# A change to a kernel

A Trainium2 kernel in raw Bass. Each change is traced through the code before it is run; then its result is given, and at the end why.

## The inputs

From the reference program:

~~~python
kernel_name = 'mk_xattn_ffn_d1_seqx_r4_e438a9'
~~~

The reference program's inputs, by name, type and shape:

~~~text
x: float32 [8, 512, 256]
ctx_1024: float32 [8, 512, 256]
L0_xattn_Wq: float32 [256, 256]
L0_xattn_bq: float32 [256]
L0_xattn_Wk: float32 [256, 256]
L0_xattn_bk: float32 [256]
L0_xattn_Wv: float32 [256, 256]
L0_xattn_bv: float32 [256]
L0_xattn_gamma: float32 [256]
L0_xattn_beta: float32 [256]
L0_ffn_gate_w: float32 [8, 256]
L0_ffn_expert_w: float32 [8, 256, 256]
~~~

## The kernel

This version passes the check below. Parts that the changes do not touch are left out, as marked.

~~~python
from contextlib import ExitStack
import concourse.bass as bass
from concourse import mybir
P = 128
F32 = mybir.dt.float32
F32R = mybir.dt.float32r
BF16 = mybir.dt.bfloat16
ALU = mybir.AluOpType
ACT = mybir.ActivationFunctionType
AX_X = mybir.AxisListType.X
H = 16
EPS = 1e-5
Q_BLOCKS = (1, 0, 1, 0, 0, 2)
K_BLOCKS = (0, 1, 1, 0, 2, 0)
Q_STORED = (1, 0, 2)
K_STORED = (2, 0, 1, 0)
Q_PAIRS = (0, 0, 1)
K_PAIRS = (1, 2, 0)
NBLK = len(Q_BLOCKS)
def xattn_ffn_kernel(nc: bass.Bass, x, ctxT, WqT, bq, WkT, bk, WvT, bv, gamma, beta, gateT, expertT, identity_in, out):
    B, S, D = x.shape
    DH = D // H
    TT = S // P
    KC = D // P
    E = gateT.shape[1]
    HG = 4
    NG = H // HG
    GALL = B * NG
    HH = H // KC
    ROWS = NBLK * DH
    SROWS = ROWS + 3
    NT = B * TT
    LOADS = 16
    with ExitStack() as ctx:
        def sb(name, shape, dt=F32):
            return ctx.enter_context(nc.sbuf_tensor(name, shape, dt))
        def sem(name):
            return ctx.enter_context(nc.semaphore(name))
        identity = sb("identity", [P, P])
        w_offset = nc.sbuf_base + (-nc.sbuf_base) % 32
        weights = sb("weights", [P, 3, KC, D])
        wk, wv, wq = [weights[:, i] for i in range(3)]
        bias_q = sb("bias_q", [P, KC])
        bias_k = sb("bias_k", [P, KC])
        bias_v = sb("bias_v", [P, D])
        gamma_bc = sb("gamma_bc", [P, D])
        beta_bc = sb("beta_bc", [P, D])
        tiny = sb("tiny", [P, 1])
        zeros = sb("zeros", [P, 32])
        eps = sb("eps", [P, 1])
        rank_weight = sb("rank_weight", [P, E])
        normed = sb("normed", [P, NT, D])
        NE = E * D + E
        v_offset = nc.sbuf_base + (-nc.sbuf_base) % 32
        v_flat = sb("v_all", [P, 2 * KC * NE])
        v_all = v_flat[:, 0:B * TT * D].rearrange("p (b t d) -> p b t d", b=B, t=TT)
        experts = v_flat[:, 0:KC * NE].rearrange("p (c n) -> p c n", c=KC)
        experts_hi = sb("experts_hi", [P, KC, NE], F32R)
        experts_lo = nc.alloc_sbuf_tensor_at("experts_lo", [P, KC, NE], F32R,
                                             offset=v_offset + 4 * KC * NE)
        xfT_hi = sb("xfT_hi", [P, 2, KC, P], F32R)
        xfT_lo = sb("xfT_lo", [P, 2, KC, P], F32R)
        work_offset = nc.sbuf_base + (-nc.sbuf_base) % 32
        work = sb("work", [P, 16384])
        q_op = sb("q_op", [P, H, S], BF16)
        k_op = sb("k_op", [P, H, S], BF16)
        v_aug = sb("v_aug", [P, 2, TT, HG, 2 * DH])
        zT = sb("zT", [P, 2, S])
        zt = sb("zt", [P, 2, DH, 2 * DH])
        z_sb = sb("z_sb", [P, 2, DH, DH])
        row_max = sb("row_max", [P, 2, 32])
        maxT = sb("maxT", [P, 2, 32])
        shift = sb("shift", [P, 2, 32])
        recip = sb("recip", [P, 2, DH])
        shift_parts = sb("shift_parts", [P, 2, 3, 32], BF16)
        shift_rest = sb("shift_rest", [P, 2, 32])
        bn = sb("bn", [P, 2, TT, 6])
        mv = sb("mv", [P, 2, TT, 2])
        std = sb("std", [P, 2, TT])
        rstd = sb("rstd", [P, 2, TT])
        ps = ctx.enter_context(nc.psum_tensor("ps", [P, 8, 512], F32))
        off = [0]
        def take(n):
            off[0] += n
            return work[:, off[0] - n:off[0]]
        x_in = [take(TT * D).rearrange("p (t d) -> p t d", t=TT) for _ in range(2)]
        ctx_in = [take(KC * S).rearrange("p (c s) -> p c s", c=KC) for _ in range(2)]
        def over_work(name, shape):
            n = shape[0] * shape[1]
            take(n)
            return nc.alloc_sbuf_tensor_at(name, [P] + shape, F32R, offset=work_offset + 4 * (off[0] - n))[:, :, :]
        xnT_hi = over_work("xnT_hi", [KC, S])
        xnT_lo = over_work("xnT_lo", [KC, S])
        wk_hi, wv_hi = [t[:, :, :, :].rearrange("p j c s -> p (j c s)").rearrange("p (c o) -> p c o", c=KC) for t in (xfT_hi, xfT_lo)]
        wq_hi = over_work("wq_hi", [KC, D])
        xn = [take(TT * D).rearrange("p (t d) -> p t d", t=TT),
# ... lines 97 to 101 left out
            "p (i j c s) -> p i j c s", i=2, j=2, c=KC)
        ctx_hi = [ctx_halves[:, 0, j] for j in range(2)]
        ctx_lo = [ctx_halves[:, 1, j] for j in range(2)]
        off[0] = 8192
        parts = [take(2 * 3 * KC * S // 2).bitcast(BF16).rearrange("p (q a m s) -> p q a m s", q=2, a=3, m=KC)
                 for _ in range(2)]
        rest = take(2 * KC * S).rearrange("p (q m s) -> p q m s", q=2, m=KC)
        probs = work[:, :].rearrange("p (g h k q) -> p g h k q", g=2, h=HG, k=TT)
        q_free, k_free = [t[:, 0:2 * HG, :].rearrange("p h s -> p (h s)").bitcast(F32) for t in (q_op, k_op)]
        x_res = [q_free[:, i * D:(i + 1) * D] for i in (0, 1)]
        u = [q_free[:, i * D:(i + 1) * D] for i in (2, 3)]
        x1 = [q_free[:, i * D:(i + 1) * D] for i in (4, 5)]
        xf = [q_free[:, i * D:(i + 1) * D] for i in (6, 7)]
        even = [k_free[:, i * D:(i + 1) * D] for i in (0, 1)]
        odd = [k_free[:, i * D:(i + 1) * D] for i in (2, 3)]
        result = [k_free[:, i * D:(i + 1) * D] for i in (4, 5)]
        smalls = k_free[:, 6 * D:7 * D]
        scaled = [work[:, i * D:(i + 2) * D].rearrange("p (e d) -> p e d", e=2) for i in (0, 2)]
        best = smalls[:, 0:1]
        tied = smalls[:, 8:8 + E]
        first = smalls[:, 16:17]
        chosen = [smalls[:, i:i + E] for i in (24, 32)]
        op_scr = nc.dram_tensor("op_scr", [B, 2, KC, len(K_STORED) * DH, HH * S], BF16, kind="Internal").ap()
        sh_scr = nc.dram_tensor("sh_scr", [2, 3, P, 32], BF16, kind="Internal").ap()
        x_b = x.rearrange("b (t p) d -> b p t d", p=P)
        ctxT_b = ctxT.rearrange("b (c p) s -> b p c s", p=P)
        x_t = x.rearrange("b (t p) d -> (b t) p d", p=P)
        out_t = out.rearrange("b (t p) d -> (b t) p d", p=P)
        wk_in = sem("wk_in")
        wv_in = sem("wv_in")
        wq_in = sem("wq_in")
        identity_loaded = sem("identity_loaded")
        bias_k_in = sem("bias_k_in")
        bias_q_in = sem("bias_q_in")
        bias_v_in = sem("bias_v_in")
        affine_in = sem("affine_in")
        w_high = sem("w_high")
        w_low = sem("w_low")
        consts_set = sem("consts_set")
        ones_set = sem("ones_set")
        x_loaded = [sem(f"x_loaded{j}") for j in range(2)]
        ctx_loaded = [sem(f"ctx_loaded{j}") for j in range(2)]
        ctx_high = sem("ctx_high")
        ctx_low = sem("ctx_low")
        var_done = sem("var_done")
        stats_step = sem("stats_step")
        std_done = sem("std_done")
        rstd_done = sem("rstd_done")
        xn_done = sem("xn_done")
        xn_kept = sem("xn_kept")
        xT_ready = sem("xT_ready")
        xnT_high = sem("xnT_high")
        xnT_low = sem("xnT_low")
        k_ready = sem("k_ready")
# ... lines 156 to 163 left out
        STORES = (len(Q_STORED) * LOADS, len(K_STORED) * LOADS)
        op_loaded = [sem(f"op_loaded{g}") for g in range(NG)]
        OP_LOADS = (len(Q_PAIRS) + len(K_PAIRS)) * LOADS
# ... lines 167 to 184 left out
        y_done = sem("y_done")
        experts_in = sem("experts_in")
        x_res_in = [sem(f"x_res_in{j}") for j in range(2)]
        experts_cut = sem("experts_cut")
        experts_ready = sem("experts_ready")
        e_stats = sem("e_stats")
        e_var = sem("e_var")
        e_std = sem("e_std")
        e_rstd = sem("e_rstd")
        u_done = sem("u_done")
        u_gamma = sem("u_gamma")
        u_beta = sem("u_beta")
        x1_done = sem("x1_done")
        xf_done = sem("xf_done")
        even_set = sem("even_set")
        xfT_ready = sem("xfT_ready")
        xfT_high = sem("xfT_high")
        xfT_low = sem("xfT_low")
        gate_ready = sem("gate_ready")
        best_done = sem("best_done")
        expert_ready = sem("expert_ready")
        mix_done = sem("mix_done")
        scaled_done = sem("scaled_done")
        sum_done = sem("sum_done")
        out_stored = [sem(f"out_stored{j}") for j in range(2)]
        EARLY = 3
        MIX = E - 2
        block = ctx.enter_context(nc.Block())
        def carry_wait_dve():
            nc.vector.memset(tiny[:, 0:1], 0.0)
        known = lambda v: isinstance(v, int)
        ST_BANKS = (0, 1, 7)
        ST_BATCH = NG * HG * TT
        def st_bank(n):
            return ps[:, ST_BANKS[n % 3], :]
        def st_before(n):
            return n - 2 if n >= 3 else max(m for m in range(-ST_BATCH, 0) if (m + ST_BATCH) % 3 == n % 3) + 1
        def mx_bank(G, n):
            if known(G) and G == 0:
                first = 2 if n == 0 or n % 2 else 0
            else:
                first = 4 - 2 * (n % 2)
            return ps[:, first:first + 2, :]
        ZT_BANK = 6
        def for_batches(eng, body):
            body(0)
            with eng.Fori(1, B - 1) as b:
                body(b)
            body(B - 1)
        @block.sync
        def _(sp):
            def load_x(n, j):
                sp.dma_start(x_in[j], x_b[n]).then_inc(x_loaded[j], LOADS)
            def load_ctx(n, j):
                sp.dma_start(ctx_in[j], ctxT_b[n]).then_inc(ctx_loaded[j], LOADS)
            def over_rows(vector):
                return vector.rearrange("(a d) -> a d", a=1).broadcast_to([P, D])
            sp.dma_start(wk, WkT.rearrange("(c p) o -> p c o", p=P)).then_inc(wk_in, LOADS)
            load_ctx(0, 0)
            load_x(0, 0)
            sp.dma_start(identity[:, :], identity_in).then_inc(identity_loaded, LOADS)
            sp.dma_start(bias_k[:, :], bk).then_inc(bias_k_in, LOADS)
            sp.dma_start(wv, WvT.rearrange("(c p) o -> p c o", p=P)).then_inc(wv_in, LOADS)
            sp.dma_start(bias_v[:, :], over_rows(bv)).then_inc(bias_v_in, LOADS)
            sp.dma_start(wq, WqT.rearrange("(c p) o -> p c o", p=P)).then_inc(wq_in, LOADS)
            sp.dma_start(bias_q[:, :], bq).then_inc(bias_q_in, LOADS)
            load_ctx(1, 1)
            load_x(1, 1)
            sp.dma_start(gamma_bc[:, :], over_rows(gamma)).then_inc(affine_in, LOADS)
            sp.dma_start(beta_bc[:, :], over_rows(beta)).then_inc(affine_in, LOADS)
            def store_parts(n, j, side):
                sp.wait_ge(lo_done[side], n + 1)
                sp.wait_ge(mid_done[side], n + 1)
                for i, part in reversed(list(enumerate((Q_STORED, K_STORED)[side]))):
                    sp.dma_start(op_scr[n, side, :, DH * i:DH * (i + 1), :].rearrange("m r (h s) -> (r h) m s", s=S),
                                 parts[j][:, side, part, :, :]).then_inc(op_stored[side][j], LOADS)
            def phase1(p):
                for j in range(2):
                    n = 2 * p + j
                    if not (known(n) and n + 2 >= B):
                        sp.wait_ge(ctx_high, n + 1)
                        sp.wait_ge(ctx_low, n + 1)
                        load_ctx(n + 2, j)
                        sp.wait_ge(xn_done, n + 1)
                        load_x(n + 2, j)
                    if not (known(n) and n == 0):
# ... lines 271 to 274 left out
            def load_op(b, g):
                m, h0 = g * HG // HH, g * HG % HH
                for side, dst, pairs in ((0, q_op, Q_PAIRS), (1, k_op, K_PAIRS)):
                    for i, start in enumerate(pairs):
                        sp.dma_start(dst[2 * DH * i:2 * DH * (i + 1), HG * g:HG * (g + 1), :],
                                     op_scr[b, side, m, DH * start:DH * (start + 2), h0 * S:(h0 + HG) * S].rearrange(
                                         "r (h s) -> r h s", s=S)).then_inc(op_loaded[g], LOADS)
# ... lines 282 to 290 left out
                                     sh_scr[g % 2, part:part + 1].rearrange("x (a c) r -> x c a r", a=4)[:, 0:HG * TT, :, :]
                                     ).then_inc(sh_loaded[g % 2], LOADS)
            phase1(0)
            with sp.Fori(1, B // 2 - 1) as p:
                phase1(p)
            for side in range(2):
                sp.wait_ge(op_stored[side][0], STORES[side])
            load_op(0, 0)
            phase1(B // 2 - 1)
            load_shift(0, 0, True)
            store_parts(B - 1, 1, 0)
            for j in range(2):
                for side in range(2):
                    sp.wait_ge(op_stored[side][j], STORES[side] * (B // 2))
            def phase2(b):
                if known(b) and b == B - 1:
                    sp.wait_ge(v_aug_done, NG * (B - 1))
                    sp.dma_start(experts[:, :, 0:E * D], expertT.rearrange("(c p) n -> p c n", p=P)).then_inc(experts_in, LOADS)
                    sp.dma_start(experts[:, :, E * D:NE], gateT.rearrange("(c p) e -> p c e", p=P)).then_inc(experts_in, LOADS)
                for g in range(NG):
                    G = NG * b + g
                    if not (known(G) and G + 3 >= GALL):
                        if not (known(G) and G == 0):
                            sp.wait_ge(st_ready, HG * TT * G)
                        load_op(b + (g + 3) // NG, (g + 3) % NG)
                    if not (known(G) and G + 1 >= GALL):
                        load_shift(G + 1, (g + 1) % NG, True)
            for_batches(sp, phase2)
            sp.wait_ge(st_ready, HG * TT * (GALL - 2))
            for j in range(2):
                sp.dma_start(x_res[j], x_t[j]).then_inc(x_res_in[j], LOADS)
            for j in range(2):
                sp.wait_ge(x1_done, j + 1)
                sp.dma_start(x_res[j], x_t[2 + j]).then_inc(x_res_in[j], LOADS)
            def phase3(pair, last):
                for j in range(2):
                    T = 2 * pair + j
                    if not last:
                        sp.wait_ge(x1_done, T + 3)
                        sp.dma_start(x_res[j], x_t[T + 4]).then_inc(x_res_in[j], LOADS)
                    sp.wait_ge(sum_done, 3 * (T + 1))
                    sp.dma_start(out_t[T], result[j]).then_inc(out_stored[j], LOADS)
# ... lines 333 to 339 left out
        def _(pool):
            nc.gpsimd.memset(eps[:, :], EPS).then_inc(consts_set, 1)
            nc.gpsimd.memset(zeros[:, :], 0.0).then_inc(consts_set, 1)
            nc.gpsimd.memset(row_max[:, :, :], 0.0).then_inc(consts_set, 1)
# ... lines 344 to 347 left out
            def low_ctx(n, j, p):
                pool.wait_ge(ctx_loaded[j], LOADS * (p + 1))
                pool.wait_ge(ctx_high, n + 1)
                if not (known(n) and n < 2):
                    pool.wait_ge(v_ready, n - 1)
                nc.gpsimd.tensor_tensor(ctx_lo[j], ctx_in[j], ctx_hi[j].bitcast(F32), ALU.subtract).then_inc(ctx_low, 1)
            def low_shift(G, i):
                pool.wait_ge(sh_hi, G + 1)
                pool.wait_ge(shift_set, G + 1)
                nc.gpsimd.tensor_tensor(shift_rest[:, i, :], shift[:, i, :], shift_parts[:, i, 0, :],
                                        ALU.subtract).then_inc(sh_rest, 1)
                pool.wait_ge(sh_rest, G + 1)
                nc.gpsimd.tensor_tensor(shift_parts[:, i, 1, :], shift_rest[:, i, :], zeros[:, :], ALU.add).then_inc(sh_mid, 1)
                pool.wait_ge(sh_mid, G + 1)
                nc.gpsimd.tensor_tensor(shift_parts[:, i, 2, :], shift_rest[:, i, :], shift_parts[:, i, 1, :],
                                        ALU.subtract).then_inc(sh_lo, 1)
            def low_part(n, j, side):
                pool.wait_ge(mid_done[side], n + 1)
                pool.wait_ge(rest_done[side], KC * (n + 1))
                nc.gpsimd.tensor_tensor(parts[j][:, side, 2, :, :], rest[:, side, :, :], parts[j][:, side, 1, :, :],
                                        ALU.subtract).then_inc(lo_done[side], 1)
# ... lines 369 to 372 left out
            def phase1(p):
                for j in range(2):
                    n = 2 * p + j
                    if not (known(n) and n + 1 >= B):
                        low_ctx(n + 1, 1 - j, p + j)
                    if not (known(n) and n == 0):
                        low_part(n - 1, 1 - j, 0)
                    low_part(n, j, 1)
# ... lines 381 to 388 left out
            def add_z(G, tile, i):
                pool.wait_ge(recip_done, G + 1)
                nc.gpsimd.tensor_tensor(z_sb[:, i, :, :], zt[:, i, :, 0:DH],
                                        recip[:, i, :].rearrange("p (c a) -> p c a", a=1).broadcast_to([P, DH, DH]),
                                        ALU.mult).then_inc(z_done, 1)
                pool.wait_ge(z_done, G + 1)
                y = normed[:, tile, :].rearrange("p (c d) -> p c d", d=DH)
                nc.gpsimd.tensor_tensor(y, y, z_sb[:, i, :, :], ALU.add).then_inc(y_done, 1)
            def phase2(b):
                for g in range(NG):
                    G = NG * b + g
                    if not (known(G) and G < 2):
                        pool.wait_ge(pv_done, G - 1)
                    nc.gpsimd.tensor_copy(v_aug[:, g % 2, :, :, 0:DH],
                                          v_all[:, b, :, HG * DH * g:HG * DH * (g + 1)].rearrange("p t (h d) -> p t h d", d=DH)
                                          ).then_inc(v_aug_done, 1)
                    if not (known(G) and G + 1 >= GALL):
                        low_shift(G + 1, (g + 1) % 2)
                    if not (known(G) and G < 2):
                        add_z(G - 2, G - 2, g % 2)
            for_batches(pool, phase2)
            def start_sum(T, j):
                pool.wait_ge(xf_done, T + 1)
                if not (known(T) and T < 2):
                    pool.wait_ge(sum_done, 3 * (T - 1))
                nc.gpsimd.tensor_tensor(even[j], x1[j], xf[j], ALU.add).then_inc(even_set, 1)
            def make_x1(T, j, p):
                pool.wait_ge(u_done, T + 1)
                nc.gpsimd.tensor_tensor(u[j], u[j], gamma_bc[:, :], ALU.mult).then_inc(u_gamma, 1)
                pool.wait_ge(u_gamma, T + 1)
                nc.gpsimd.tensor_tensor(u[j], u[j], beta_bc[:, :], ALU.add).then_inc(u_beta, 1)
                pool.wait_ge(u_beta, T + 1)
                pool.wait_ge(x_res_in[j], LOADS * (p + 1))
                if not (known(T) and T < 2):
                    pool.wait_ge(xf_done, T - 1)
                nc.gpsimd.tensor_tensor(x1[j], u[j], x_res[j], ALU.add).then_inc(x1_done, 1)
            def finish_sum(T, j, p):
                pool.wait_ge(mix_done, MIX * (T + 1))
                nc.gpsimd.tensor_tensor(even[j], even[j], odd[j], ALU.add).then_inc(sum_done, 1)
                for e in range(2):
                    pool.wait_ge(scaled_done, 2 * T + e + 1)
                    pool.wait_ge(sum_done, 3 * T + e + 1)
                    if e == 1 and not (known(T) and T < 2):
                        pool.wait_ge(out_stored[j], LOADS * p)
                    nc.gpsimd.tensor_tensor((even, result)[e][j], even[j], scaled[j][:, e, :], ALU.add).then_inc(sum_done, 1)
# ... lines 434 to 438 left out
            def phase3(p):
                for j in range(2):
                    T = 2 * p + j
                    if not (known(T) and T + 1 >= NT):
                        start_sum(T + 1, 1 - j)
                    if not (known(T) and T + 3 >= NT):
                        make_x1(T + 3, 1 - j, p + 1 + j)
                    if known(T) and T == 0:
                        add_z(GALL - 1, GALL - 1, 1)
                    finish_sum(T, j, p)
# ... lines 449 to 454 left out
        def _(act):
            act.wait_ge(consts_set, 1)
            def take_std(n, j):
                act.wait_ge(var_done, n + 1)
                nc.scalar.activation(std[:, j, :], mv[:, j, :, 1], ACT.Sqrt, bias=eps[:, 0:1]).then_inc(std_done, 1)
            def high_parts(n, j, p, side, ready, bank, bias):
                act.wait_ge(ready, n + 1)
                if not (known(p) and p == 0):
                    act.wait_ge(op_stored[side][j], STORES[side] * p)
                for m in range(KC):
                    nc.scalar.activation(parts[j][:, side, 0, m, :], ps[:, bank + m, :], ACT.Identity,
                                         bias=bias[:, m:m + 1]).then_inc(hi_done[side], 1)
            def middle_part(n, j, side):
                act.wait_ge(rest_done[side], KC * (n + 1))
                nc.scalar.activation(parts[j][:, side, 1, :, :], rest[:, side, :, :], ACT.Copy).then_inc(mid_done[side], 1)
            def high_shift(G, i):
                act.wait_ge(maxT_ready, G + 1)
                if not (known(G) and G < 2):
                    act.wait_ge(sh_stored, LOADS * (G - 1))
                nc.scalar.activation(shift_parts[:, i, 0, :], maxT[:, i, :], ACT.Copy, scale=-1.0).then_inc(sh_hi, 1)
                nc.scalar.activation(shift[:, i, :], maxT[:, i, :], ACT.Copy, scale=-1.0).then_inc(shift_set, 1)
            def high_ctx(n, j, p):
                act.wait_ge(ctx_loaded[j], LOADS * (p + 1))
                if not (known(n) and n < 2):
                    act.wait_ge(v_ready, n - 1)
                nc.scalar.activation(ctx_hi[j], ctx_in[j], ACT.Copy).then_inc(ctx_high, 1)
            act.wait_ge(wk_in, LOADS)
            nc.scalar.activation(wk_hi, wk, ACT.Copy).then_inc(w_high, 1)
            high_ctx(0, 0, 0)
            take_std(0, 0)
            act.wait_ge(wv_in, LOADS)
            nc.scalar.activation(wv_hi, wv, ACT.Copy).then_inc(w_high, 1)
            act.wait_ge(wq_in, LOADS)
            nc.scalar.activation(wq_hi, wq, ACT.Copy).then_inc(w_high, 1)
            act.wait_ge(bias_k_in, LOADS)
            act.wait_ge(bias_q_in, LOADS)
            def phase1(p):
                for j in range(2):
                    n = 2 * p + j
                    last = known(n) and n == B - 1
                    if not last:
                        high_ctx(n + 1, 1 - j, p + j)
                    high_parts(n, j, p, 1, k_ready, 4, bias_k)
                    act.wait_ge(xT_ready, n + 1)
                    nc.scalar.activation(xnT_hi, ps[:, 0:KC, :], ACT.Copy).then_inc(xnT_high, 1)
                    if not last:
                        take_std(n + 1, 1 - j)
# ... lines 502 to 504 left out
                    act.wait_ge(xn_done, n + 1)
                    nc.scalar.activation(normed[:, bass.ds(TT * n, TT), :], xn[j], ACT.Copy).then_inc(xn_kept, 1)
                    high_parts(n, j, p, 0, q_ready, 4 if last else 2, bias_q)
            phase1(0)
# ... lines 509 to 513 left out
            def e_take_std(r, n=2):
                act.wait_ge(e_var, r + 1)
                if not (known(r) and r == 0):
                    act.wait_ge(e_rstd, r)
                nc.scalar.activation(std[:, 0, 0:n], mv[:, 0, 0:n, 1], ACT.Sqrt, bias=eps[:, 0:1]).then_inc(e_std, 1)
            def take_zT(G, i):
                act.wait_ge(pv_done, G + 1)
                if not (known(G) and G < 2):
                    act.wait_ge(zt_done, G - 1)
                elif G == 0:
                    act.wait_ge(xn_kept, B)
                nc.scalar.activation(zT[:, i, :], ps[:, ZT_BANK, :], ACT.Copy).then_inc(zT_done, 1)
            def phase2(b):
                for g in range(NG):
                    G = NG * b + g
                    for h in range(HG):
                        for kt in range(TT):
                            n = HG * TT * G + TT * h + kt
                            act.wait_ge(st_ready, n + 1)
                            if h == 0 and kt == 0 and known(G) and G == 1:
                                for side in range(2):
                                    for j in range(2):
                                        act.wait_ge(op_stored[side][j], STORES[side] * (B // 2))
                            if h == 0 and kt == 0 and not (known(G) and G < 2):
                                act.wait_ge(pv_done, G - 1)
                            nc.scalar.activation(probs[:, g % 2, h, kt, :], st_bank(TT * (HG * g + h) + kt), ACT.Exp).then_inc(exp_done, 1)
                            if h == 1 and kt == 0 and not (known(G) and G + 1 >= GALL):
                                high_shift(G + 1, (g + 1) % 2)
                    if not (known(G) and G < 1):
                        take_zT(G - 1, (g + 1) % 2)
                    if known(G) and G == GALL - 3:
                        e_take_std(0, EARLY)
            for_batches(act, phase2)
            def take_xfT(T, j):
                act.wait_ge(xfT_ready, T + 1)
                if not (known(T) and T < 2):
                    act.wait_ge(expert_ready, (E // 2) * (T - 1))
                nc.scalar.activation(xfT_hi[:, j, :, :], ps[:, 4, 0:D].rearrange("p (c s) -> p c s", c=KC), ACT.Copy).then_inc(xfT_high, 1)
            def scale_last(T, j):
                act.wait_ge(best_done, 4 * (T + 1))
                if not (known(T) and T < 2):
                    act.wait_ge(sum_done, 3 * (T - 1))
                act.wait_ge(expert_ready, (E // 2) * (T + 1))
                for e in range(2):
                    nc.scalar.activation(scaled[j][:, e, :], ps[:, E // 2 - 1, e * D:(e + 1) * D], ACT.Copy,
                                         scale=chosen[j][:, MIX + e:MIX + e + 1]).then_inc(scaled_done, 1)
            e_take_std(1)
            take_xfT(0, 0)
            take_zT(GALL - 1, 1)
            def phase3(p):
                for j in range(2):
                    T = 2 * p + j
                    if not (known(T) and T + 1 >= NT):
                        e_take_std(T + 2)
                        take_xfT(T + 1, 1 - j)
                    scale_last(T, j)
            phase3(0)
            with act.Fori(1, NT // 2 - 1) as p:
                phase3(p)
            phase3(NT // 2 - 1)
        @block.vector
        def _(dve):
            def batch_stats(n, j, p):
                dve.wait_ge(x_loaded[j], LOADS * (p + 1))
                for t in range(TT):
                    nc.vector.bn_stats(bn[:, j, t, :], x_in[j][:, t, :]).then_inc(stats_step, 1)
                dve.wait_ge(stats_step, TT * (n + 1))
                carry_wait_dve()
                for t in range(TT):
                    ins = nc.vector.bn_aggr(mv[:, j, t, :], bn[:, j, t, :])
                ins.then_inc(var_done, 1)
            def norm_batch(n, j):
                dve.wait_ge(std_done, n + 1)
                nc.vector.reciprocal(rstd[:, j, :], std[:, j, :]).then_inc(rstd_done, 1)
                dve.wait_ge(rstd_done, n + 1)
                dve.wait_ge(var_done, n + 1)
                if not (known(n) and n < 2):
                    dve.wait_ge(xT_ready, n - 1)
                    dve.wait_ge(xn_kept, n - 1)
                for t in range(TT):
                    ins = nc.vector.tensor_scalar(xn[j][:, t, :], x_in[j][:, t, :], mv[:, j, t, 0:1], rstd[:, j, t:t + 1],
                                                  ALU.subtract, ALU.mult)
                ins.then_inc(xn_done, 1)
            def take_rest(n, j, side, bank, bias):
                if not (known(n) and n == 0):
                    dve.wait_ge(lo_done[side], n)
                    dve.wait_ge(mid_done[side], n)
                for m in range(KC):
                    dve.wait_ge(hi_done[side], KC * n + m + 1)
                    nc.vector.scalar_tensor_tensor(rest[:, side, m, :], ps[:, bank + m, :], bias[:, m:m + 1],
                                                   parts[j][:, side, 0, m, :], ALU.add, ALU.subtract).then_inc(rest_done[side], 1)
            def row_maxima(G, i, unit):
                dve.wait_ge(scores_ready, 2 * HG * G + unit + 1)
                nc.vector.reduce_max(row_max[:, i, 2 * unit:2 * unit + 2], mx_bank(G, unit), AX_X).then_inc(max_done, 1)
            def transpose_max(G, i):
                dve.wait_ge(max_done, 2 * HG * (G + 1))
                if not (known(G) and G < 2):
                    dve.wait_ge(shift_set, G - 1)
                nc.vector.transpose(maxT[:, i, :], row_max[:, i, :]).then_inc(maxT_ready, 1)
            def low_weight(i, w, w_hi, w_lo):
                dve.wait_ge(w_high, i + 1)
                nc.vector.tensor_tensor(w_lo, w, w_hi.bitcast(F32), ALU.subtract).then_inc(w_low, 1)
# ... lines 616 to 626 left out
            def phase1(p):
                for j in range(2):
                    n = 2 * p + j
                    last = known(n) and n == B - 1
                    def first_max(*units):
                        if last:
                            for unit in units:
                                row_maxima(0, 0, unit)
# ... lines 635 to 643 left out
                    dve.wait_ge(xnT_high, n + 1)
                    nc.vector.tensor_tensor(xnT_lo, ps[:, 0:KC, :], xnT_hi.bitcast(F32), ALU.subtract).then_inc(xnT_low, 1)
                    first_max(1)
                    if not last:
                        norm_batch(n + 1, 1 - j)
                    dve.wait_ge(v_ready, n + 1)
                    for i in range(2):
                        ins = nc.vector.tensor_tensor(v_all[:, n, 2 * i:2 * i + 2, :],
                                                      ps[:, 6 + i, :].rearrange("p (t d) -> p t d", t=2),
                                                      bias_v[:, :].rearrange("p (a d) -> p a d", a=1).broadcast_to([P, 2, D]), ALU.add)
                    ins.then_inc(v_done, 1)
                    first_max(2, 3, 4)
                    if last:
# ... lines 657 to 663 left out
            def token_major(G, i):
                dve.wait_ge(zT_done, G + 1)
                if not (known(G) and G < 2):
                    dve.wait_ge(z_done, G - 1)
                nc.vector.transpose(zt[:, i, :, :], zT[:, i, :].rearrange("p (a c) -> p c a", c=DH)).then_inc(zt_done, 1)
                dve.wait_ge(zt_done, G + 1)
                nc.vector.reciprocal(recip[:, i, :], zt[:, i, :, DH]).then_inc(recip_done, 1)
# ... lines 671 to 673 left out
            def gather_stats(slots, count):
                dve.wait_ge(e_stats, count)
                carry_wait_dve()
                for i in slots:
                    ins = nc.vector.bn_aggr(mv[:, 0, i, :], bn[:, 0, i, :])
                ins.then_inc(e_var, 1)
            def invert_std(r, n):
                dve.wait_ge(e_std, r + 1)
                nc.vector.reciprocal(rstd[:, 0, 0:n], std[:, 0, 0:n]).then_inc(e_rstd, 1)
            def apply_norm(i, T, j, slot):
                if i == 0:
                    if not (known(T) and T < 2):
                        dve.wait_ge(x1_done, T - 1)
                elif not (known(T) and T < 2):
                    dve.wait_ge(even_set, T - 1)
                    dve.wait_ge(xfT_ready, T - 1)
                nc.vector.tensor_scalar((u, xf)[i][j], source[i](T, j), mv[:, 0, slot, 0:1], rstd[:, 0, slot:slot + 1],
                                        ALU.subtract, ALU.mult).then_inc((u_done, xf_done)[i], 1)
# ... lines 692 to 703 left out
                    apply_norm(i, *t, i)
            def phase2(b):
                for g in range(NG):
                    G = NG * b + g
                    for unit in range(2 * HG):
                        if not (known(G) and G + 2 >= GALL):
                            row_maxima(G + 2, g % 2, unit)
                        if unit == 0 and not (known(G) and G + 1 >= GALL):
                            transpose_max(G + 1, (g + 1) % 2)
                        if unit == 2 and not (known(G) and G < 2):
                            token_major(G - 2, g % 2)
                    if known(G) and G == GALL - 4:
                        dve.wait_ge(y_done, EARLY)
                        for T in range(EARLY):
                            nc.vector.bn_stats(bn[:, 0, T, :], normed[:, T, :]).then_inc(e_stats, 1)
                        gather_stats(range(EARLY), EARLY)
                    if known(G) and G == GALL - 2:
                        dve.wait_ge(experts_in, 2 * LOADS)
                        nc.vector.tensor_copy(experts_hi[:, :, :], experts).then_inc(experts_cut, 1)
                        invert_std(0, EARLY)
                        dve.wait_ge(e_rstd, 1)
                        dve.wait_ge(st_ready, HG * TT * (GALL - 2))
                        apply_norm(0, 0, 0, 0)
                        apply_norm(0, 1, 1, 1)
            for_batches(dve, phase2)
            dve.wait_ge(experts_cut, 1)
            dve.wait_ge(v_aug_done, GALL)
            nc.vector.tensor_tensor(experts_lo[:, :, :], experts, experts_hi[:, :, :].bitcast(F32), ALU.subtract).then_inc(experts_ready, 1)
            def choose(T, j, step):
                score = ps[:, 5, D - E:D]
                if step == 0:
                    dve.wait_ge(gate_ready, T + 1)
                    nc.vector.reduce_max(best, score, AX_X).then_inc(best_done, 1)
                elif step == 1:
                    dve.wait_ge(best_done, 4 * T + 1)
                    nc.vector.scalar_tensor_tensor(tied, score, best, rank_weight[:, :], ALU.is_equal, ALU.mult).then_inc(best_done, 1)
                elif step == 2:
                    dve.wait_ge(best_done, 4 * T + 2)
                    nc.vector.reduce_max(first, tied, AX_X).then_inc(best_done, 1)
                else:
                    if not (known(T) and T < 2):
                        dve.wait_ge(scaled_done, 2 * (T - 1))
                    dve.wait_ge(best_done, 4 * T + 3)
                    nc.vector.tensor_scalar(chosen[j], rank_weight[:, :], first, None, ALU.is_equal).then_inc(best_done, 1)
            def mix(T, j, e):
                if e == 0:
                    dve.wait_ge(best_done, 4 * T + 4)
                    dve.wait_ge(even_set, T + 1)
                if e % 2 == 0:
                    dve.wait_ge(expert_ready, (E // 2) * T + e // 2 + 1)
                if e >= 2:
                    dve.wait_ge(mix_done, MIX * T + e - 1)
                out_e = ps[:, e // 2, (e % 2) * D:(e % 2 + 1) * D]
                if e == 1:
                    if not (known(T) and T < 2):
                        dve.wait_ge(sum_done, 3 * (T - 1))
                    nc.vector.tensor_scalar(odd[j], out_e, chosen[j][:, e:e + 1], None, ALU.mult).then_inc(mix_done, 1)
                else:
                    total = (even, odd)[e % 2][j]
                    nc.vector.scalar_tensor_tensor(total, out_e, chosen[j][:, e:e + 1], total, ALU.mult, ALU.add).then_inc(mix_done, 1)
            def low_xfT(T, j):
                dve.wait_ge(xfT_high, T + 1)
                if not (known(T) and T < 2):
                    dve.wait_ge(expert_ready, (E // 2) * (T - 1))
                nc.vector.tensor_tensor(xfT_lo[:, j, :, :], ps[:, 4, 0:D].rearrange("p (c s) -> p c s", c=KC),
                                        xfT_hi[:, j, :, :].bitcast(F32), ALU.subtract).then_inc(xfT_low, 1)
            apply_norm(0, 2, 0, 2)
            dve.wait_ge(x1_done, 1)
            nc.vector.bn_stats(bn[:, 0, 1, :], x1[0]).then_inc(e_stats, 1)
            gather_stats([1], EARLY + 1)
            token_major(GALL - 2, 0)
            invert_std(1, 2)
            dve.wait_ge(e_rstd, 2)
            dve.wait_ge(e_var, 2)
            apply_norm(1, 0, 0, 1)
            low_xfT(0, 0)
            dve.wait_ge(y_done, GALL - 4)
            def phase3(p):
                for j in range(2):
                    T = 2 * p + j
                    def early():
                        choose(T, j, 0)
                        choose(T, j, 1)
                    def middle():
                        choose(T, j, 2)
                        choose(T, j, 3)
                    def late():
                        mix(T, j, 0)
                        mix(T, j, 1)
# ... lines 793 to 812 left out
            phase3(NT // 2 - 1)
        @block.tensor
        def _(pe):
            def thirds(dst, pairs):
                for n, (l, r) in enumerate(pairs):
                    ins = nc.tensor.matmul(dst, l, r, start=(n == 0), stop=(n == len(pairs) - 1))
                return ins
            batch_of = {}
            def G_batch(G):
                return G // NG if known(G) else batch_of["b"]
            def G_pair(G):
                return G // 2 + 1 if known(G) else 2 * batch_of["b"] + batch_of["g"] // 2 + 1
            def score_unit(G, g, h, half):
                for qt in (2 * half, 2 * half + 1):
                    score(G, g, h, qt)
            def score(G, g, h, qt):
                unit = 2 * h + qt // 2
                if qt % 2 == 0:
# ... lines 831 to 842 left out
                hd = HG * g + h
                ins = nc.tensor.matmul(mx_bank(G, unit)[:, qt % 2, :], q_op[0:ROWS, hd, qt * P:(qt + 1) * P], k_op[0:ROWS, hd, :],
                                       start=True, stop=True)
                if qt % 2:
                    ins.then_inc(scores_ready, 1)
            def phase1(p):
                for j in range(2):
# ... lines 850 to 852 left out
                    def first_max(*units):
                        if last:
                            for unit in units:
                                score_unit(0, 0, unit // 2, unit % 2)
# ... lines 857 to 863 left out
                    for m in range(KC):
                        cols = slice(m * P, (m + 1) * P)
                        ins = thirds(ps[:, 4 + m, :], [(w[:, c, cols], t[:, c, :]) for c in range(KC) for w, t in (
                            (wk_hi, ctx_hi[j]), (wk_lo, ctx_hi[j]), (wk_hi, ctx_lo[j]))])
                    ins.then_inc(k_ready, 1)
                    first_max(0)
                    if first:
# ... lines 871 to 874 left out
                    for t in range(TT):
                        for c in range(KC):
                            ins = nc.tensor.transpose(ps[:, c, t * P:(t + 1) * P], xn[j][:, t, c * P:(c + 1) * P], identity[:, :])
                    ins.then_inc(xT_ready, 1)
                    if first:
                        pe.wait_ge(w_low, 2)
# ... lines 881 to 883 left out
                    for t in range(TT):
                        rows = slice(t * P, (t + 1) * P)
                        ins = thirds(ps[:, 6 + t // 2, (t % 2) * D:(t % 2 + 1) * D], [(x[:, c, rows], w[:, c, :]) for c in range(KC) for x, w in (
                            (ctx_hi[j], wv_hi), (ctx_lo[j], wv_hi), (ctx_hi[j], wv_lo))])
                    ins.then_inc(v_ready, 1)
                    first_max(1, 2, 3)
                    if first:
# ... lines 891 to 898 left out
                    for m in range(KC):
                        cols = slice(m * P, (m + 1) * P)
                        ins = thirds(ps[:, (4 if last else 2) + m, :], [(w[:, c, cols], t[:, c, :]) for c in range(KC) for w, t in (
                            (wq_hi, xnT_hi), (wq_lo, xnT_hi), (wq_hi, xnT_lo))])
                    ins.then_inc(q_ready, 1)
                    first_max(*range(4, 2 * HG))
            phase1(0)
# ... lines 906 to 912 left out
            def shifted(G, g, h, kt):
                n = TT * (HG * g + h) + kt
                if h == 0 and kt == 0:
                    pe.wait_ge(sh_loaded[g % 2], 3 * LOADS * G_pair(G))
                if not (known(G) and TT * HG * G + TT * h + kt < 3):
                    pe.wait_ge(exp_done, ST_BATCH * G_batch(G) + st_before(n))
                hd = HG * g + h
                nc.tensor.matmul(st_bank(n), k_op[0:SROWS, hd, kt * P:(kt + 1) * P], q_op[0:SROWS, hd, :],
                                 start=True, stop=True).then_inc(st_ready, 1)
            def attend(G, i, kt):
                if kt == 0:
                    pe.wait_ge(v_aug_done, G + 1)
                    if not (known(G) and G == 0):
                        pe.wait_ge(zT_done, G)
                pe.wait_ge(exp_done, HG * TT * G + (HG - 1) * TT + kt + 1)
                for h in range(HG):
                    ins = nc.tensor.matmul(ps[2 * DH * h:2 * DH * (h + 1), ZT_BANK, :], v_aug[:, i, kt, h, :],
                                           probs[:, i, h, kt, :], start=(kt == 0), stop=(kt == TT - 1),
                                           tile_position=(0, 2 * DH * h))
                if kt == TT - 1:
                    ins.then_inc(pv_done, 1)
            for h in range(HG):
                for half in range(2):
                    score_unit(1, 1, h, half)
            def phase2(b):
                for g in range(NG):
                    G = NG * b + g
                    def mx(h, half, second):
                        if not (known(G) and G + 2 >= GALL):
                            batch_of["b"] = b + (g + 2) // NG
                            score(G + 2, (g + 2) % NG, h, 2 * half + second)
                    def st(h, kt):
                        batch_of["b"], batch_of["g"] = b, g
                        shifted(G, g, h, kt)
                    for h in range(HG):
                        st(h, 0)
                        mx(h, 0, 0)
                        st(h, 1)
                        mx(h, 0, 1)
                        st(h, 2)
                        if not (known(G) and G == 0):
                            attend(G - 1, (g + 1) % 2, h)
                        mx(h, 1, 0)
                        st(h, 3)
                        mx(h, 1, 1)
            for_batches(pe, phase2)
            def transpose_xf(T, j):
                pe.wait_ge(xf_done, T + 1)
                if not (known(T) and T == 0):
                    pe.wait_ge(xfT_low, T)
                for c in range(KC):
                    ins = nc.tensor.transpose(ps[:, 4, c * P:(c + 1) * P], xf[j][:, c * P:(c + 1) * P], identity[:, :])
                ins.then_inc(xfT_ready, 1)
            def halves(T, j, dst, cols):
                passes = [(l, r, c) for c in range(KC) for l, r in ((xfT_hi, experts_hi), (xfT_lo, experts_hi), (xfT_hi, experts_lo))]
                for n, (l, r, c) in enumerate(passes):
                    ins = nc.tensor.matmul(dst, l[:, j, c, :], r[:, c, cols], start=(n == 0), stop=(n == len(passes) - 1))
                return ins
            def gates(T, j):
                pe.wait_ge(xfT_high, T + 1)
                pe.wait_ge(xfT_low, T + 1)
                if not (known(T) and T == 0):
                    pe.wait_ge(best_done, 4 * T)
                halves(T, j, ps[:, 5, 0:D], slice(NE - D, NE)).then_inc(gate_ready, 1)
            def expert_pair(T, j, i):
                if not (known(T) and T == 0):
                    if i < MIX // 2:
                        pe.wait_ge(mix_done, MIX * (T - 1) + 2 * i + 2)
                    else:
                        pe.wait_ge(scaled_done, 2 * T)
                halves(T, j, ps[:, i, :], slice(2 * D * i, 2 * D * (i + 1))).then_inc(expert_ready, 1)
            for kt in range(TT):
                if kt == TT - 1:
                    pe.wait_ge(max_done, 2 * HG * GALL)
                    transpose_xf(0, 0)
                attend(GALL - 1, 1, kt)
            pe.wait_ge(exp_done, HG * TT * GALL)
            pe.wait_ge(experts_ready, 1)
            pe.wait_ge(experts_cut, 1)
            gates(0, 0)
            def phase3(p):
                for j in range(2):
                    T = 2 * p + j
                    more = not (known(T) and T + 1 >= NT)
                    for i in range(E // 2):
                        expert_pair(T, j, i)
                        if i == 1 and more:
                            transpose_xf(T + 1, 1 - j)
                    if more:
                        gates(T + 1, 1 - j)
            phase3(0)
            with pe.Fori(1, NT // 2 - 1) as p:
                phase3(p)
            phase3(NT // 2 - 1)
def kernel(x, ctx_1024, L0_xattn_Wq, L0_xattn_bq, L0_xattn_Wk, L0_xattn_bk, L0_xattn_Wv, L0_xattn_bv,
# ... lines 1008 to 1011 left out
    D = x.shape[-1]
# ... lines 1013 to 1016 left out
    arrays = {
# ... lines 1018 to 1026 left out
        "beta": c(L0_xattn_beta),
        "gateT": c(np.asarray(L0_ffn_gate_w).T),
        "expertT": c(np.transpose(np.asarray(L0_ffn_expert_w), (2, 0, 1)).reshape(D, -1)),
        "identity_in": np.eye(P, dtype=np.float32),
    }
    nc = bacc.Bacc("TRN2", target_bir_lowering=False, num_devices=1)
    args = [nc.dram_tensor(f"in_{k}", a.shape, mybir.dt.from_np(a.dtype), kind="ExternalInput").ap() for k, a in arrays.items()]
    out = nc.dram_tensor("out_0", x.shape, F32, kind="ExternalOutput").ap()
# ... lines 1035 to 1038 left out
~~~

## The check

Each version is built for the chip and then run in the instruction-level simulator with its race detector on. The run must end, and the outputs must be finite and agree with the reference within bounds. A version can fail by a data race, a semaphore race, a deadlock, NaN or inf, wrong values, a read of memory that it has not written, or a refusal by the build. The simulator fills memory that was never written with NaN and refuses most reads of bytes that still belong to an earlier tile.

## Change 1, to the kernel above

~~~diff
--- before.py
+++ after.py
@@ -50,11 +50,12 @@
         eps = sb("eps", [P, 1])
         rank_weight = sb("rank_weight", [P, E])
         normed = sb("normed", [P, NT, D])
-        NE = E * D + E
+        NE = E * D
         v_offset = nc.sbuf_base + (-nc.sbuf_base) % 32
         v_flat = sb("v_all", [P, 2 * KC * NE])
         v_all = v_flat[:, 0:B * TT * D].rearrange("p (b t d) -> p b t d", b=B, t=TT)
         experts = v_flat[:, 0:KC * NE].rearrange("p (c n) -> p c n", c=KC)
+        gate = sb("gate", [P, KC, E])
         experts_hi = sb("experts_hi", [P, KC, NE], F32R)
         experts_lo = nc.alloc_sbuf_tensor_at("experts_lo", [P, KC, NE], F32R,
                                              offset=v_offset + 4 * KC * NE)
@@ -116,6 +117,7 @@
         odd = [k_free[:, i * D:(i + 1) * D] for i in (2, 3)]
         result = [k_free[:, i * D:(i + 1) * D] for i in (4, 5)]
         smalls = k_free[:, 6 * D:7 * D]
+        xfT = [work[:, (4 + i * KC) * D:(4 + i * KC) * D + KC * P].rearrange("p (c s) -> p c s", c=KC) for i in range(2)]
         scaled = [work[:, i * D:(i + 2) * D].rearrange("p (e d) -> p e d", e=2) for i in (0, 2)]
         best = smalls[:, 0:1]
         tied = smalls[:, 8:8 + E]
@@ -135,6 +137,7 @@
         bias_q_in = sem("bias_q_in")
         bias_v_in = sem("bias_v_in")
         affine_in = sem("affine_in")
+        gate_in = sem("gate_in")
         w_high = sem("w_high")
         w_low = sem("w_low")
         consts_set = sem("consts_set")
@@ -199,6 +202,7 @@
         even_set = sem("even_set")
         xfT_ready = sem("xfT_ready")
         xfT_high = sem("xfT_high")
+        xfT_whole = sem("xfT_whole")
         xfT_low = sem("xfT_low")
         gate_ready = sem("gate_ready")
         best_done = sem("best_done")
@@ -250,6 +254,7 @@
             sp.dma_start(bias_q[:, :], bq).then_inc(bias_q_in, LOADS)
             load_ctx(1, 1)
             load_x(1, 1)
+            sp.dma_start(gate[:, :, :], gateT.rearrange("(c p) e -> p c e", p=P)).then_inc(gate_in, LOADS)
             sp.dma_start(gamma_bc[:, :], over_rows(gamma)).then_inc(affine_in, LOADS)
             sp.dma_start(beta_bc[:, :], over_rows(beta)).then_inc(affine_in, LOADS)
             def store_parts(n, j, side):
@@ -305,8 +310,7 @@
             def phase2(b):
                 if known(b) and b == B - 1:
                     sp.wait_ge(v_aug_done, NG * (B - 1))
-                    sp.dma_start(experts[:, :, 0:E * D], expertT.rearrange("(c p) n -> p c n", p=P)).then_inc(experts_in, LOADS)
-                    sp.dma_start(experts[:, :, E * D:NE], gateT.rearrange("(c p) e -> p c e", p=P)).then_inc(experts_in, LOADS)
+                    sp.dma_start(experts, expertT.rearrange("(c p) n -> p c n", p=P)).then_inc(experts_in, LOADS)
                 for g in range(NG):
                     G = NG * b + g
                     if not (known(G) and G + 3 >= GALL):
@@ -478,6 +482,7 @@
                 if not (known(n) and n < 2):
                     act.wait_ge(v_ready, n - 1)
                 nc.scalar.activation(ctx_hi[j], ctx_in[j], ACT.Copy).then_inc(ctx_high, 1)
+            nc.scalar.activation(std[:, 0, 0:1], eps[:, 0:1], ACT.Copy).then_inc(std_done, 1)
             act.wait_ge(wk_in, LOADS)
             nc.scalar.activation(wk_hi, wk, ACT.Copy).then_inc(w_high, 1)
             high_ctx(0, 0, 0)
@@ -549,6 +554,7 @@
                 if not (known(T) and T < 2):
                     act.wait_ge(expert_ready, (E // 2) * (T - 1))
                 nc.scalar.activation(xfT_hi[:, j, :, :], ps[:, 4, 0:D].rearrange("p (c s) -> p c s", c=KC), ACT.Copy).then_inc(xfT_high, 1)
+                nc.scalar.activation(xfT[j], ps[:, 4, 0:D].rearrange("p (c s) -> p c s", c=KC), ACT.Copy).then_inc(xfT_whole, 1)
             def scale_last(T, j):
                 act.wait_ge(best_done, 4 * (T + 1))
                 if not (known(T) and T < 2):
@@ -583,7 +589,7 @@
                     ins = nc.vector.bn_aggr(mv[:, j, t, :], bn[:, j, t, :])
                 ins.then_inc(var_done, 1)
             def norm_batch(n, j):
-                dve.wait_ge(std_done, n + 1)
+                dve.wait_ge(std_done, n + 2)
                 nc.vector.reciprocal(rstd[:, j, :], std[:, j, :]).then_inc(rstd_done, 1)
                 dve.wait_ge(rstd_done, n + 1)
                 dve.wait_ge(var_done, n + 1)
@@ -718,7 +724,7 @@
                             nc.vector.bn_stats(bn[:, 0, T, :], normed[:, T, :]).then_inc(e_stats, 1)
                         gather_stats(range(EARLY), EARLY)
                     if known(G) and G == GALL - 2:
-                        dve.wait_ge(experts_in, 2 * LOADS)
+                        dve.wait_ge(experts_in, LOADS)
                         nc.vector.tensor_copy(experts_hi[:, :, :], experts).then_inc(experts_cut, 1)
                         invert_std(0, EARLY)
                         dve.wait_ge(e_rstd, 1)
@@ -730,7 +736,7 @@
             dve.wait_ge(v_aug_done, GALL)
             nc.vector.tensor_tensor(experts_lo[:, :, :], experts, experts_hi[:, :, :].bitcast(F32), ALU.subtract).then_inc(experts_ready, 1)
             def choose(T, j, step):
-                score = ps[:, 5, D - E:D]
+                score = ps[:, 5, 0:E]
                 if step == 0:
                     dve.wait_ge(gate_ready, T + 1)
                     nc.vector.reduce_max(best, score, AX_X).then_inc(best_done, 1)
@@ -960,6 +966,7 @@
                 pe.wait_ge(xf_done, T + 1)
                 if not (known(T) and T == 0):
                     pe.wait_ge(xfT_low, T)
+                    pe.wait_ge(xfT_whole, T)
                 for c in range(KC):
                     ins = nc.tensor.transpose(ps[:, 4, c * P:(c + 1) * P], xf[j][:, c * P:(c + 1) * P], identity[:, :])
                 ins.then_inc(xfT_ready, 1)
@@ -969,12 +976,16 @@
                     ins = nc.tensor.matmul(dst, l[:, j, c, :], r[:, c, cols], start=(n == 0), stop=(n == len(passes) - 1))
                 return ins
             def gates(T, j):
-                pe.wait_ge(xfT_high, T + 1)
-                pe.wait_ge(xfT_low, T + 1)
+                pe.wait_ge(xfT_whole, T + 1)
                 if not (known(T) and T == 0):
                     pe.wait_ge(best_done, 4 * T)
-                halves(T, j, ps[:, 5, 0:D], slice(NE - D, NE)).then_inc(gate_ready, 1)
+                for c in range(KC):
+                    ins = nc.tensor.matmul(ps[:, 5, 0:E], xfT[j][:, c, :], gate[:, c, :], start=(c == 0), stop=(c == KC - 1))
+                ins.then_inc(gate_ready, 1)
             def expert_pair(T, j, i):
+                if i == 0:
+                    pe.wait_ge(xfT_high, T + 1)
+                    pe.wait_ge(xfT_low, T + 1)
                 if not (known(T) and T == 0):
                     if i < MIX // 2:
                         pe.wait_ge(mix_done, MIX * (T - 1) + 2 * i + 2)
@@ -987,6 +998,7 @@
                     transpose_xf(0, 0)
                 attend(GALL - 1, 1, kt)
             pe.wait_ge(exp_done, HG * TT * GALL)
+            pe.wait_ge(gate_in, LOADS)
             pe.wait_ge(experts_ready, 1)
             pe.wait_ge(experts_cut, 1)
             gates(0, 0)
~~~

### Trace

1. Diff in order.
- `NE = E * D`: shrinks `v_flat`, `experts`, `experts_hi`, `experts_lo`. New `gate` [P, KC, E].
- `xfT`: two F32 views of `work`.
- Semaphores `gate_in`, `xfT_whole`.
- SP: new load of `gate`. The experts load becomes one DMA.
- ACT: a first Copy into `std[:, 0, 0:1]` raising `std_done`. `take_xfT` gains a second read of PSUM bank 4.
- DVE: `std_done` target n + 2, `experts_in` target LOADS, `score` at bank 5 columns 0:E.
- PE: `transpose_xf` also waits on `xfT_whole`. `gates` waits on `xfT_whole` and runs KC F32 matmuls. `expert_pair` takes over the high/low waits. `gate_in` is waited on once.

2. Sizes. `ps[:, 6 + t // 2, (t % 2) * D:...]` fills a 512-column bank with two D, so D = 256, KC = 2, DH = 16. The `ps[:, c, t * P:...]` transposes give S = 512, TT = 4. Expert banks 0..3 beside banks 4 and 5 give E = 8, MIX = 6. B is bounded by B·1024 ≤ 8224 before, so B ≤ 8.

3. Does `v_all` still fit? `v_flat` is now 2·2·2048 = 8192 floats, and B = 8 needs exactly 8192. `experts` covers floats 0..4095 and `experts_lo` starts at byte 4·4096 = 16384, ending at 32768, the end of `v_flat`. At B = 8, the DMA behind `v_aug_done >= NG*(B-1)` covers batches 0..3, which Pool has copied. The write of `experts_lo` follows `v_aug_done >= GALL`. `gate` lies after `v_flat`, so neither view reaches it. Growth is 64 bytes against shrinkage of 128 and 64 bytes. Space and overlap hold.

4. Experts semaphore. One DMA raises `experts_in` by 16, and DVE waits for 16. The full 16 means all data landed. The shapes [128, 2, 2048] agree on both sides.

5. `gate`. The SP DMA writes all 16 floats per partition, then `pe.wait_ge(gate_in, LOADS)` stands before `gates(0, 0)`. One DMA uses that semaphore. The first read therefore finds written data.

6. Warm-up Copy. ACT first waits on `consts_set >= 1`, and the first Pool memset is of `eps`. The Copy reads `eps` and raises `std_done` to 1. `take_std(0)` brings 2, and `norm_batch(0)` waits for 2. A middle case n = 3 waits for 5: four `take_std` calls plus one. The last, n = 7, waits for 9, which is the total. `take_std(0)` rewrites `std[:, 0, :]` only after its wait on `var_done >= 1`, which DVE raises after its own wait on `w_high`, and nothing reads the warm-up value. The counts match.

7. Does `xfT` collide with other views of `work`? `xfT[0]` is floats 1024..1279 and `xfT[1]` is 1536..1791. `scaled` ends at 1023. `probs` with g = 0 covers 0..8191, last read by `attend(GALL - 2)`. ACT's `take_zT(GALL - 2)` in the last group waits on `pv_done >= GALL - 1`, before `take_xfT(0, 0)`. `attend(GALL - 1, 1, kt)` reads floats from 8192 on. No unordered access remains there.

8. Reuse of `xfT[j]`. For T = 2, ACT waits on `expert_ready >= 4`. The PE order is gates(0), pairs of 0, gates(1), so the fourth pair follows gates(0), and matmuls complete in program order. T = 3 waits for 8, after gates(1). The last tile follows the same rule. Write after read is ordered.

9. Gate matmul. The stationary operand is [128, 128] F32 and the moving operand [128, 8] F32, both in SBUF, with output `ps[:, 5, 0:8]`. `attend` already multiplies F32 operands. c = 0 starts and c = 1 stops. DVE reads 0:E, the same columns. For T ≥ 1, `best_done >= 4*T` retires earlier score reads, and for T = 0 `max_done` retires the maxima in bank 5. Values and legality hold.

10. Moved waits. Pair 0 of each tile waits on `xfT_high >= T+1` and `xfT_low >= T+1` before reading those halves, and pairs 1..3 follow on PE. `transpose_xf(T+1)` waits for `xfT_low` and `xfT_whole` of T+1, so PE cannot write bank 4 under either reader. ACT raises `xfT_whole` right after `xfT_high` without a new wait, so no cycle appears from the printed lines. Part of DVE phase3 is left out, but `low_xfT(0, 0)` is printed before it.

11. Bank 4 between ACT and DVE. ACT runs, in order:
`activation(xfT_hi[...], ps[:, 4, 0:D]...).then_inc(xfT_high, 1)`
`activation(xfT[j], ps[:, 4, 0:D]...).then_inc(xfT_whole, 1)`.
DVE runs `dve.wait_ge(xfT_high, T + 1)` and then `tensor_tensor(xfT_lo..., ps[:, 4, 0:D]..., ...)`. Is the second ACT read ordered with the DVE read? For T = 0, `xfT_high` reaches 1 when the first copy completes. DVE starts, and the second ACT copy is queued directly behind the first with no wait. DVE never waits on `xfT_whole`, which appears only in `transpose_xf` and `gates`, both on PE. ACT never waits on `xfT_low`.

12. Is a read against a read harmless? The Trainium skill's PSUM page says ScalarE and VectorE reading one bank and quadrant at once raise PSUM_COLLISION, reads against reads included, and that readers mostly get wrong data. Both operands span all 128 partitions and the same 256 columns, so every quadrant of bank 4 is shared. Before the change the only ACT read finished before `xfT_high`, which ordered the two engines.

13. Could timing separate them? At T = 0, DVE has finished `apply_norm(1, 0, 0, 1)` and goes directly to `low_xfT(0, 0)`, while the transpose and the first ACT copy are still to come. It is thus waiting when `xfT_high` arrives, exactly when ACT begins its second read. Overlap is the expected case. Other printed splits keep banks apart: `high_parts` raises `hi_done` per m, and `take_rest` reads bank + m only after that; the xnT pair has one ACT read before `xnT_high`.

14. Weighing. Space, counts, lifetimes in `work`, operand rules and the moved waits all close. One fault stands: the unordered ACT and DVE reads of PSUM bank 4, first met at tile 0 of the last phase and repeated for each tile. Doubt remains only over whether the detector counts two reads as a bank conflict. The forecast is a PSUM bank conflict reported as a data race.

Verdict before the run: it fails with a data race (chance of passing: 32 in 100).

### Result

The version failed with a data race.

~~~text
PsumBankConflict: PSUM bank conflict (core 0): DVE READ(ps) and the earlier Activation READ(ps) both use PSUM bank 4, partitions 0-31, and nothing orders them: the earlier instruction is Activation instruction #695 and engine DVE is only synchronized with Activation instructions through #694.
Prior Instruction I-1959 : ACT Activation out=[dt.float32@work_set+1024:[[16384, 128], [1, 256]]] in=[dt.float32@ps_set+2048:[[4096, 128], [1, 256]], 0, 1, 0] func=ActivationFunctionType.Copy  update:S[xfT_whole]++1
Current Instruction I-2777 : DVE TensorTensor wait:S[xfT_high]>=1 out=[dt.float32r@xfT_lo_set:[[512, 128], [1, 256]]] in=[dt.float32@ps_set+2048:[[4096, 128], [1, 256]], dt.float32@xfT_hi_set:[[512, 128], [1, 256]]] op=AluOpType.subtract  update:S[xfT_low]++1
~~~

## Trying a fix

Steps 11 to 13 found this fault. Activation I-1959 (instruction #695) is the `xfT_whole` copy reading `ps` bank 4. DVE I-2777 waits only for `xfT_high` >= 1, which covers Activation through #694, so `low_xfT` must also wait for that copy.

~~~diff
--- before.py
+++ after.py
@@ -770,4 +770,5 @@
             def low_xfT(T, j):
                 dve.wait_ge(xfT_high, T + 1)
+                dve.wait_ge(xfT_whole, T + 1)
                 if not (known(T) and T < 2):
                     dve.wait_ge(expert_ready, (E // 2) * (T - 1))
~~~

Each `xfT_low` subtract now starts after both ACT reads of bank 4, and `transpose_xf` still holds the next PE write behind `xfT_low` and `xfT_whole`. The count T + 1 matches one increment per tile, and the next increment follows the DVE wait through that transpose. The whole copy waits on nothing from its own subtract, so no cycle appears. The remaining risk is a later fault in the new gate path, whose printed counts and lifetimes close. Chance of passing: 90 in 100.

The patched version passed the check.

The run confirms that ordering `low_xfT` behind the `xfT_whole` copy removes the conflict, and that no further fault shows under the check; the patched version was not run on a chip. The added wait cures the fault and keeps the whole change. It gives up only the overlap of the second ACT read with the DVE subtract, which the bank rule forbids. The new gate path is kept as changed.

## Why change 1 failed

The deciding rule is in the Trainium skill's PSUM page: ScalarE and VectorE must not access one bank and quadrant at the same time, reads against reads included. Before the change, the tile's single ACT read of bank 4 ended before `xfT_high` let DVE start.

A chip would be harmed if the reads overlap: the page reports an error status and mostly wrong data for colliding readers.

The trace in hindsight. The forecast was right. Step 11 decided it by asking whether DVE ever waits on `xfT_whole`, and step 12 supplied the read-against-read rule. The result settles the doubt in step 14 over "whether the detector counts two reads as a bank conflict": it does. Step 13's "Overlap is the expected case" is a timing estimate that the message does not measure; it reports only a missing order. Step 14's "repeated for each tile" rests partly on the left-out lines of DVE's `phase3`. The patched version passed, which agrees with the steps that found the other counts, lifetimes and moved waits in order.

To carry over. When a change adds an access to a PSUM bank, check that it is ordered, in either direction, with every access that another engine makes to the same bank and quadrant, because the PSUM page counts two reads there as a collision too. A wait on an earlier instruction of the same engine, as on `xfT_high` here, does not cover an access that follows it.
